# A change to a kernel

A Trainium2 kernel in raw Bass. Each change is traced through the code before it is run; then its result is given, and at the end why.

## The inputs

From the reference program:

~~~python
kernel_name = 'mk_conv_attn_hybrid_d2_conv_nchw256_r4_57004c'
~~~

The reference program's inputs, by name, type and shape:

~~~text
x: float32 [8, 64, 56, 56]
L0_conv_weight: float32 [64, 576]
L1_attn_Wq: float32 [64, 64]
L1_attn_bq: float32 [64]
L1_attn_Wk: float32 [64, 64]
L1_attn_bk: float32 [64]
L1_attn_Wv: float32 [64, 64]
L1_attn_bv: float32 [64]
L1_ffn_gate_w: float32 [64, 16]
L1_ffn_gate_b: float32 [16]
L1_ffn_w1: float32 [16, 64, 128]
L1_ffn_w2: float32 [16, 64, 128]
L1_ffn_w3: float32 [16, 128, 64]
~~~

## The kernel

This version passes the check below. Parts that the changes do not touch are left out, as marked.

~~~python
import concourse.bass as bass
from concourse import mybir
from contextlib import ExitStack
f32 = mybir.dt.float32
f32r = mybir.dt.float32r
i32 = mybir.dt.int32
u32 = mybir.dt.uint32
ALU = mybir.AluOpType
ACT = mybir.ActivationFunctionType
AX = mybir.AxisListType
BATCHES, CHANNELS, SIDE = 8, 64, 56
TOKENS = SIDE * SIDE
ROWS = 8
CHUNK = ROWS * SIDE
CHUNKS = TOKENS // CHUNK
ALL = BATCHES * CHUNKS
TILE = 112
PER = CHUNK // TILE
TILES = TOKENS // TILE
PAD = SIDE + 2
TAPS = 9
KERNEL = 3
EXPERTS, HIDDEN, TOP = 16, 128, 2
SLOTS = 128
SORTED_MOST = TOP * TOKENS // SLOTS + EXPERTS - 1
SLICE = -(-SORTED_MOST // CHUNKS)
PAIRS = SLICE // 2
SORTED_TILES = SLICE * CHUNKS
DIGIT = EXPERTS.bit_length() - 1
LAST_PAIRS = -(-(SORTED_MOST - SLICE * (CHUNKS - 1)) // 2)
ALL_PAIRS = PAIRS * (CHUNKS - 1) + LAST_PAIRS
FX_PARTS = ((0, 3), (3, PAIRS))
OCOLS = CHANNELS + 1
GN_EPS, LN_EPS = 1e-5, 1e-5
ONE = 1
ROWS_MOVED = 16 * TOP * PER
assert SLICE % 2 == 0 and TOKENS % CHUNK == 0 and 0 < LAST_PAIRS <= FX_PARTS[0][1]
LAG = {"pre": -CHUNKS, "post": 1, "experts": CHUNKS + 4}
SCATTERS = ((0,), (1, 2, 3), (4, 5, 6), (), (), (), ())
COMBINES = {5: (0, 1), 6: (2, 3), 7: (4, 5), 8: (6,)}
COMBINE_AT, COMBINED_AT = (11, 19, 22), (12, 21, 23)
LATE = ALL + 5
LAST = LATE + 2 * CHUNKS - 1
STEPS = [(2, "pre", "normed"),
         (4, "post", "attended"), (4, "post", "residual"), (4, "post", "norm2"), (4, "pre", "conv"), (4, "pre", "convolved"),
         (6, "held", "hold"), (7, "pre", "tokens"), (7, "post", "apply2"), (8, "post", "turned2"), (8, "pre", "norm1"),
         (10, "post", "gate"), (11, "post", "picked"), (12, "post", "gate_exp"), (12, "pre", "apply1"),
         (13, "post", "gates"), (14, "pre", "turned"), (21, "stats", "stats"),
         (22, "stats", "mean"), (23, "stats", "deviation"), (24, "stats", "variance"), (25, "stats", "scale")]
EXPERT_STEPS = sorted(
    (at + 5 * g, order, name, g) for g in range(PAIRS) for at, order, name in
    ((1, 1, "fx"), (3, 3, "hidden"), (3, 4, "gated"), (5, 0, "turn"), (7, 2, "down")))
NEXT_QUERIES = 0
KEYS = slice(1, CHANNELS)
MAX_FROM, MAX_TO = 2, 25
GROUP = 4
Z_AFTER = 2
PROBS = 6
SHIFT = 26
def wait_apart(engine, sem, value):
    engine.wait_ge(sem, value)
    engine.nop(nofuse=True)
def moved(count, parity):
    return (count + 1 - parity) // 2 * ROWS_MOVED
class Link:
    def __init__(self, engine, sem, start):
        self.engine, self.sem, self.start, self.count = engine, sem, start, 0
    def __call__(self, instruction, apart=False):
        instruction.then_inc(self.sem, 1)
        self.count += 1
        (wait_apart if apart else type(self.engine).wait_ge)(self.engine, self.sem, ONE + self.start + self.count)
class At:
    def __init__(self, u, c):
        self.u, self.c, self.static = u, c, isinstance(c, int)
        self.n = CHUNKS * u + c
        self.attends = 0 <= u < BATCHES
        self.ahead = self.attends and not (u == BATCHES - 1 and self.static and c == CHUNKS - 1)
        self.next_u = u + 1 if self.static and c == CHUNKS - 1 else u
        self.next_c = 0 if self.static and c == CHUNKS - 1 else c + 1
    def index(self, stage):
        return min(max(self.n - LAG[stage], 0), ALL)
    def active(self, stage):
        if stage == "held":
            return self.attends
        if stage == "stats":
            return 0 <= self.u + 2 < BATCHES
        return 0 <= self.n - LAG[stage] < ALL
    def scatters(self):
        return [CHUNKS * (self.u - 1) + c for c in SCATTERS[self.c]] if 0 <= self.u - 1 < BATCHES else []
    def combines(self):
        if self.n >= LATE:
            return [(2, ALL - 2 * CHUNKS + self.n - LATE)]
        image, place = (self.u - 3, self.c + CHUNKS) if self.c < 2 else (self.u - 2, self.c)
        chunks = COMBINES[place] if place in COMBINES and 0 <= image < BATCHES - 2 else ()
        return [(slot + 2 - len(chunks), CHUNKS * image + c) for slot, c in enumerate(chunks)]
    def stores(self):
        if self.attends:
            return [self] if self.active("experts") else []
        ends = self.n == ALL + LAG["experts"] - 1
        return [At(*divmod(n, CHUNKS)) for n in range(self.n - 1, self.n + ends) if ALL <= n < ALL + LAG["experts"]]
    def combined_before(self):
        return sum(len(At(*divmod(n, CHUNKS)).combines()) for n in range(self.n))
    def batch(self, stage):
        return (self.n - LAG[stage]) // CHUNKS
    def pair_count(self):
        return LAST_PAIRS if self.static and self.chunk("experts") == CHUNKS - 1 else PAIRS
    def pairs_before(self):
        index = self.index("experts")
        return index // CHUNKS * ALL_PAIRS + index % CHUNKS * PAIRS
    def chunk(self, stage):
        return self.index(stage) - CHUNKS * self.batch(stage)
def alone_pairs():
    bodies = [At(*divmod(n, CHUNKS)) for n in range(ALL, ALL + LAG["experts"])]
    return [(at, pair) for at in bodies for pair in range(at.pair_count())]
def expert_steps(at):
    if at.attends:
        return [(i, name, at, pair) for i, _, name, pair in EXPERT_STEPS
                if at.active("experts") and pair < at.pair_count()]
    steps, pairs = [], alone_pairs()
    here = [k for k, (mine, _) in enumerate(pairs) if mine.n == at.n]
    if here and here[-1] == len(pairs) - 1:
        here += [len(pairs) + k for k in range(3)]
    for place, k in enumerate(here):
        for name, behind in (("fx", 0), ("hidden", 1), ("gated", 1), ("down", 3), ("turn", 2)):
            if 0 <= k - behind < len(pairs):
                steps.append((1 + 4 * place, name) + pairs[k - behind])
    return steps
def iterations(engine, body):
    for n in range(-CHUNKS - 1, LAST + 1):
        body(At(*divmod(n, CHUNKS)))
def build(nc, x, conv_w, wq, bq, wk, bk, wv, bv, gate_w, gate_b, w1, w2, w3, out):
    def scratch(name, shape):
        return nc.dram_tensor(name, shape, f32, kind="Internal").ap()
    sorted_x = [scratch(f"sorted_x{p}", (2 * ALL_PAIRS * SLOTS, 2 * CHANNELS)) for p in range(2)]
    sorted_y = [scratch(f"sorted_y{p}", (2 * ALL_PAIRS * SLOTS, CHANNELS)) for p in range(2)]
    kept = scratch("kept", (ALL, TILE, PER * CHANNELS))
    x_v = x.rearrange("b c h w -> b c (h w)")
    out_v = out.rearrange("b c h w -> b c (h w)")
    ctx = ExitStack()
    with ctx:
        def sb(name, shape, dt=f32):
            return ctx.enter_context(nc.sbuf_tensor(name, shape, dt))
        def pb(name, shape, dt=f32):
            return ctx.enter_context(nc.psum_tensor(name, shape, dt))
        ident = sb("ident", [128, 128])
        pair_mean = sb("pair_mean", [128, 128])
        before = sb("before", [TILE, TILE])
        ones = sb("ones", [TILE, TILE])
        minus_half = sb("minus_half", [128, PER])
        expert_i = sb("expert_i", [TILE, EXPERTS], i32)
        expert_f = sb("expert_f", [TILE, EXPERTS])
        tile_i = sb("tile_i", [TILE, SORTED_TILES], i32)
        tile_f = sb("tile_f", [TILE, SORTED_TILES])
        not_first = sb("not_first", [TILE, EXPERTS * TILES])
        raw_w = sb("raw_w", [128, TAPS * CHANNELS])
        raw_a = sb("raw_a", [CHANNELS, 3, CHANNELS])
        wT = sb("wT", [128, 2, KERNEL, CHANNELS])
        wq_a = sb("wq_a", [CHANNELS, 2, CHANNELS])
        wk_a = sb("wk_a", [CHANNELS, 2, CHANNELS])
        wv_a = sb("wv_a", [CHANNELS, 2, CHANNELS])
        qk_hi = sb("qk_hi", [128, 128], f32r)
        qk_lo = sb("qk_lo", [128, 128], f32r)
        w_out = sb("w_out", [128, OCOLS])
        w12 = [sb(f"w12_{part}", [128, EXPERTS, 2 * HIDDEN], f32r) for part in ("hi", "lo")]
        w3s = sb("w3s", [HIDDEN, EXPERTS, CHANNELS])
        gate_s = sb("gate_s", [128, EXPERTS])
        gate_bb = sb("gate_bb", [TILE, EXPERTS])
        x_st = sb("x_st", [128, CHUNK])
        gn_stats = sb("gn_stats", [128, CHUNKS, 6])
        gn_mv = sb("gn_mv", [128, 2])
        gn_mean, gn_d, gn_q, gn_e, gn_var, gn_rstd, gn_bias = [
            sb(f"gn_{n}", [128, 1]) for n in ("mean", "d", "q", "e", "var", "rstd", "bias")]
        xh = sb("xh", [128, ROWS + 1, SIDE])
        x_now = sb("x_now", [128, CHUNK // 2])
        xg = sb("xg", [128, ROWS + 1, PAD])
        x_conv = sb("x_conv", [128, CHUNK // 2])
        tok = sb("tok", [TILE, TILES, CHANNELS])
        tok_held = sb("tok_held", [TILE, PER, CHANNELS])
        ln_s = sb("ln_s", [TILE, 4, PER])
        ln2_s = sb("ln2_s", [TILE, 4, PER])
        ln_c = sb("ln_c", [TILE, PER, CHANNELS])
        ln2_c = sb("ln2_c", [TILE, PER, CHANNELS])
        ln_q = sb("ln_q", [TILE, PER, CHANNELS])
        xn = sb("xn", [TILE, PER, 2, CHANNELS], f32r)
        k_a = [sb(f"k_a{p}", [128, TOKENS], f32r) for p in range(2)]
        v_s = [sb(f"v_s{p}", [TILE, TILES, CHANNELS]) for p in range(2)]
        q_a = sb("q_a", [128, 2, CHUNK], f32r)
        q_b = sb("q_b", [128, 2, CHUNK], f32r)
        prob = [sb(f"prob{i}", [TILE, CHUNK]) for i in range(PROBS)]
        max_part = sb("max_part", [TILE, PER, CHUNKS])
        max_neg = sb("max_neg", [TILE, PER])
        z_s = sb("z_s", [128, CHUNK])
        row_inv = sb("row_inv", [TILE, PER])
        t_now = sb("t_now", [TILE, PER, CHANNELS])
        xn2 = sb("xn2", [TILE, TILES, 2, CHANNELS], f32r)
        xn2T = sb("xn2T", [128, CHUNK])
        logit = sb("logit", [TILE, PER, EXPERTS])
        top8 = sb("top8", [TILE, PER, 8])
        top8_i = sb("top8_i", [TILE, PER, 8], u32)
        top_f = sb("top_f", [TILE, PER, TOP])
        pick1 = sb("pick1", [TILE, EXPERTS, TILES])
        pick2 = sb("pick2", [TILE, EXPERTS, TILES])
        gates = sb("gates", [TILE, 4, 2, TILES])
        gate_d = sb("gate_d", [TILE, PER])
        gate_e = sb("gate_e", [TILE, PER])
        picks = sb("picks", [TILE, EXPERTS, TILES])
        in_tile = sb("in_tile", [TILE, EXPERTS, TILES])
        upto = sb("upto", [TILE, EXPERTS, TILES])
        total_i = sb("total_i", [TILE, EXPERTS], i32)
        padded = sb("padded", [TILE, EXPERTS])
        run_end = sb("run_end", [TILE, EXPERTS])
        run_start = sb("run_start", [TILE, EXPERTS])
        tile_expert_f = sb("tile_expert_f", [TILE, SORTED_TILES])
        digit = sb("digit", [TILE, SLICE])
        digits = sb("digits", [TILE, CHUNKS, SLICE])
        code_f = sb("code_f", [TILE, CHUNKS, 2])
        codes = sb("codes", [TILE, 4, CHUNKS, 2], i32)
        slot_f = sb("slot_f", [TILE, TOP, TILES])
        slot = sb("slot", [TILE, 4, TOP, TILES], u32)
        fx = sb("fx", [SLOTS, SLICE, 2, CHANNELS])
        fxT = sb("fxT", [128, 2 * SLOTS], f32r)
        th = sb("th", [SLOTS, 2, HIDDEN])
        up = sb("up", [SLOTS, 2, HIDDEN])
        hid = sb("hid", [SLOTS, 2, HIDDEN])
        hidT = sb("hidT", [HIDDEN, 2 * SLOTS])
        fy = [sb(f"fy{p}", [SLOTS, SLICE, CHANNELS]) for p in range(2)]
        spare = (w3s[:].rearrange("p e c -> p (e c)"),
                 fx[:].rearrange("p t a c -> p (t a c)"))
        first_image = [at[:, half * CHUNK:(half + 1) * CHUNK] for at in spare for half in range(2)] + [z_s[:], xn2T[:], x_st[:]]
        got = [[sb(f"got{p}_{m}", [TILE, PER, CHANNELS]) for m in range(TOP)] for p in range(2)]
        tc = [sb(f"tc{p}", [TILE, PER, CHANNELS]) for p in range(2)]
        t_out = sb("t_out", [TILE, PER, 128])
        out_s = sb("out_s", [CHANNELS, CHUNK])
        ps_s = [pb(f"ps_s{i}", [128, 512]) for i in range(2)]
        ps_m = [pb(f"ps_m{i}", [128, 512]) for i in range(2)]
        ps_o = pb("ps_o", [128, 512])
        ps_x = pb("ps_x", [128, 512])
        ps_y = pb("ps_y", [128, 512])
        ps_z = pb("ps_z", [128, 512])
        started = ctx.enter_context(nc.semaphore("started"))
        names = """weights_in w12_in w_twice wt_done wt_ready aug_link aug_ready qk_prod_done qk_hi_ready qk_ready consts pool_chain
            w12_link w12_ready image_in w3_in x_st_in stats_done gn_link gn_mean_ready gn_mean_done gn_dev_ready gn_var_done
            gn_var_ready gn_rstd_ready gn_scale_ready xh_in xg_ready border_ready
            conv_done xconv_ready tt_done tok_ready ln_link ln_var ln_rstd xn_link xn_ready xt_done
            q_done q_ready k_ready
            qa_ready max_done max_red maxneg_ready shiftT_done shift_ready s_done p_ready pv_done
            z_ready outp_done o_link o_used t_out_dma
            ln2_link r_var r_rstd xn2_link r_xn_ready r_t_done r_t_ready logit_done r_link gates_link logit_used gate_d_ready gate_e_ready
            gate_ready picks_ready total_done total_ready rank_done rank_ready rt_link slots_ready experts_ready
            held zeroed scattered0 scattered1 fx_a_in fx_b_in fx_t_done fxT_ready h_done th_ready f_link hid_ready ht_done
            ht_ready y_done fy_ready fy_out0 fy_out1 gathered0 gathered1 tc_in0 tc_in1 c_link c_ready c_t_done out_ready
            stored""".split()
        s = {n: ctx.enter_context(nc.semaphore(n)) for n in names}
        block = ctx.enter_context(nc.Block())
        def cols(c):
            return bass.ds(c * CHUNK, CHUNK)
        def tiles(c):
            return bass.ds(c * PER, PER)
        def wide(ap, shape):
            return ap.to_broadcast(shape)
        def halo(at, half):
            return slice(1 if at.c == 0 and half == 0 else 0, ROWS if at.c == CHUNKS - 1 and half == 1 else ROWS + 1)
        def edges(n):
            return n // CHUNKS * 2 + (1 if n % CHUNKS < CHUNKS - 1 else 2)
        @block.sync
        def _(sp):
# ... lines 267 to 281 left out
            def load_halo(b, c, count):
                wait_apart(sp, s["xconv_ready"], ONE + count)
                for half in range(2):
                    rows = halo(At(b - 1, c), half)
                    first = c * ROWS - 1 + half + rows.start
                    sp.dma_start(xh[64 * half:64 * half + 64, rows, :].rearrange("p h w -> p (h w)"),
                                 x_v[b, :, bass.ds(first * SIDE, (rows.stop - rows.start) * SIDE)])\
                        .then_inc(s["xh_in"], 16)
                for half in range(2):
                    sp.dma_start(x_now[64 * half:64 * half + 64, :],
                                 x_v[b, :, bass.ds(c * CHUNK + half * (CHUNK // 2), CHUNK // 2)]).then_inc(s["xh_in"], 16)
            def load_slice(at, part):
                nxt = At(at.next_u, at.next_c) if at.static else None
                active, b, c, count = (at.active("experts"), at.batch("experts"), at.chunk("experts") + 1, PAIRS) \
                    if nxt is None else \
                    (nxt.active("experts"), nxt.batch("experts"), nxt.chunk("experts"), nxt.pair_count())
                first, last = FX_PARTS[part]
                if active and first < count:
                    if part == 0:
                        for parity in range(2):
                            wait_apart(sp, s[f"scattered{parity}"], moved((b + 1) * CHUNKS, parity))
                    if at.active("experts"):
                        wait_apart(sp, s["fx_t_done"], ONE + at.pairs_before() + min(last, at.pair_count()))
                    last = min(last, count)
                    sp.dma_start(fx[:, 2 * first:2 * last, :, :].rearrange("p t a c -> p t (a c)"),
                                 sorted_x[b % 2][bass.ds((c * SLICE + 2 * first) * SLOTS, 2 * (last - first) * SLOTS)]
                                 .rearrange("(t p) c -> p t c", p=SLOTS)).then_inc((s["fx_a_in"], s["fx_b_in"])[part], 16)
            def store_out(k):
                wait_apart(sp, s["out_ready"], ONE + k + 1)
                sp.dma_start(out_v[k // CHUNKS, :, cols(k % CHUNKS)], out_s[:]).then_inc(s["stored"], 16)
            def body(at, following=None):
                if at.active("stats") and at.u > -2:
                    n = at.n + 2 * CHUNKS
                    wait_apart(sp, s["stats_done"], ONE + n)
                    for half in range(2):
                        sp.dma_start(x_st[64 * half:64 * half + 64, :], x_v[at.u + 2, :, cols(at.c)])\
                            .then_inc(s["x_st_in"], 16)
                for _, k in at.combines():
                    if k >= 1:
                        wait_apart(sp, s["c_ready"], ONE + k - 1)
                    sp.dma_start(tc[k % 2][:].rearrange("p a c -> p (a c)"),
                                 kept[bass.ds(k, 1)].rearrange("a p c -> (a p) c")).then_inc(s[f"tc_in{k % 2}"], 16)
                if at.u == -2:
                    sp.wait_ge(s["stats_done"], ONE + CHUNKS)
                    sp.dma_start(w3s[:], w3.rearrange("e h c -> h e c")).then_inc(s["w3_in"], 16)
                    load_halo(0, 0, 0)
                if at.u == -1:
                    for pair in [at.c, at.c + 1] if at.static and at.c == CHUNKS - 1 else [at.c]:
                        wait_apart(sp, s["w12_ready"], ONE + pair)
                        for half in range(2):
                            for m, w in enumerate((w1, w2)):
                                sp.dma_start((th, up)[m][64 * half:64 * half + 64],
                                             w[bass.ds(pair * 2, 2)].rearrange("e c h -> c e h")).then_inc(s["w12_in"], 16)
                if at.active("post"):
                    r = at.index("post")
                    wait_apart(sp, s["o_used"], ONE + r + 1)
                    sp.dma_start(kept[bass.ds(r, 1)].rearrange("a p c -> (a p) c"),
                                 t_now[:].rearrange("p a c -> p (a c)")).then_inc(s["t_out_dma"], 16)
                if at.active("pre") and following is not None:
                    b, c = following
                    load_halo(b, c, at.index("pre") + 1)
                load_slice(at, 0)
                load_slice(at, 1)
                for _, k in at.combines():
                    store_out(k)
                for mine in at.stores():
                    e, b, many = mine.index("experts"), mine.batch("experts"), 2 * mine.pair_count()
                    wait_apart(sp, s["fy_ready"], ONE + mine.pairs_before() + mine.pair_count())
                    if b >= 2:
                        for parity in range(2):
                            wait_apart(sp, s[f"gathered{parity}"], moved((b - 1) * CHUNKS, parity))
                    sp.dma_start(sorted_y[b % 2][bass.ds(mine.chunk("experts") * (SLICE * SLOTS), many * SLOTS)]
                                 .rearrange("(t p) c -> p t c", p=SLOTS), fy[e % 2][:, 0:many, :]).then_inc(s[f"fy_out{e % 2}"], 16)
            for n in range(-CHUNKS - 1, LAST + 1):
                at, nxt = [At(*divmod(m, CHUNKS)) for m in (n, n + 1)]
                body(at, (nxt.u + 1, nxt.c) if n >= -CHUNKS and nxt.u + 1 < BATCHES else None)
            sp.wait_ge(s["stored"], ONE + 16 * ALL)
        @block.gpsimd
        def _(pool):
            g = nc.gpsimd
            for n in names:
                if n not in ("zeroed", "scattered0", "scattered1", "gathered0", "gathered1"):
                    g.sem_inc(s[n], 1)
            g.sem_inc(started, 1)
            pool.wait_ge(started, 1)
            chain = Link(pool, s["pool_chain"], 0)
            chain(g.memset(ident[:], 0.0))
            chain(g.affine_select(out=ident[:], in_=ident[:], compare_op=ALU.not_equal, fill=1.0, base=0,
                                  pattern=[[-1, 128]], channel_multiplier=1))
            chain(g.memset(pair_mean[:], 0.5))
            pm = pair_mean[:].rearrange("p (j k) -> p j k", k=2)
            chain(g.affine_select(out=pm, in_=pm, compare_op=ALU.is_ge, fill=0.0, base=0,
                                  pattern=[[-2, 64], [0, 2]], channel_multiplier=1))
            chain(g.affine_select(out=pm, in_=pm, compare_op=ALU.is_ge, fill=0.0, base=1,
                                  pattern=[[2, 64], [0, 2]], channel_multiplier=-1))
            chain(g.memset(ones[:], 1.0))
            chain(g.affine_select(out=before[:], in_=ones[:], compare_op=ALU.is_gt, fill=0.0, base=0,
                                  pattern=[[1, TILE]], channel_multiplier=-1))
            chain(g.memset(minus_half[:], -0.5))
            for first, last in FX_PARTS:
                for j in range(2 * (last - first)):
                    chain(g.memset(digit[:, 2 * first + j:2 * first + j + 1], float(EXPERTS ** j)))
            chain(g.iota(expert_i[:], pattern=[[1, EXPERTS]], base=0, channel_multiplier=0))
            chain(g.iota(tile_i[:], pattern=[[SLOTS, SORTED_TILES]], base=0, channel_multiplier=0))
            chain(g.tensor_copy(expert_f[:], expert_i[:]))
            chain(g.tensor_copy(tile_f[:], tile_i[:]))
            chain(g.memset(not_first[:], 1.0))
            chain(g.memset(not_first[:].rearrange("p (e t) -> p e t", t=TILES)[:, :, 0:1], 0.0))
            chain(g.memset(xg[:], 0.0))
            for p in range(2):
                chain(g.memset(v_s[p][:, :, 0:1], 1.0))
            chain(g.memset(xn[:, :, :, 0:1].bitcast(f32), 1.0))
            chain(g.memset(wq_a[:, 1, 0:1], 0.0))
            chain(g.memset(wk_a[:, 0, 0:1], 0.0))
            chain(g.memset(w_out[:], 0.0))
            for half in range(2):
                chain(g.memset(w_out[64 * half:64 * half + 1, CHANNELS:OCOLS], 1.0))
            chain(g.memset(t_out[:, :, CHANNELS:128], 0.0))
            chain(g.memset(fy[0][:], 0.0))
            g.memset(gn_q[:], 0.0).then_inc(s["consts"], 1)
            for p in range(2):
                for c in range(CHUNKS):
                    many = min(SLICE, 2 * ALL_PAIRS - c * SLICE)
                    for half in range(2):
                        g.dma_start(sorted_x[p][c * SLICE * SLOTS:(c * SLICE + many) * SLOTS, half * CHANNELS:(half + 1) * CHANNELS]
                                    .rearrange("(t p) c -> p t c", p=SLOTS), fy[0][:, 0:many, :])\
                            .then_inc(s["zeroed"], 16)
            pool.wait_ge(s["zeroed"], 4 * 16 * CHUNKS)
            def scatter(m):
                b, c = divmod(m, CHUNKS)
                wait_apart(pool, s["slots_ready"], ONE + b + 1)
                if m >= 2:
                    wait_apart(pool, s[f"scattered{m % 2}"], m // 2 * ROWS_MOVED)
                wait_apart(pool, s["r_xn_ready"], ONE + m + 1)
                if b >= 2:
                    wait_apart(pool, s["fx_a_in"], ONE + (b - 1) * CHUNKS * 16)
                    wait_apart(pool, s["fx_b_in"], ONE + (b - 1) * (CHUNKS - 1) * 16)
                for j in range(c * PER, (c + 1) * PER):
                    for k in range(TOP):
                        g.indirect_dma_start(
                            out=sorted_x[b % 2], out_offset=bass.IndirectOffsetOnAxis(ap=slot[:, b % 4, k, j:j + 1], axis=0),
                            in_=xn2[:, j, :, :].bitcast(f32).rearrange("p a c -> p (a c)"), in_offset=None).then_inc(s[f"scattered{m % 2}"], 16)
            def gather(k):
                b, c = divmod(k, CHUNKS)
                for parity in range(2):
                    wait_apart(pool, s[f"fy_out{parity}"], ONE + ((b + 1) * CHUNKS + 1 - parity) // 2 * 16)
                if k >= 1:
                    wait_apart(pool, s["c_ready"], ONE + k - 1)
                wait_apart(pool, s["slots_ready"], ONE + b + 1)
                for j in range(PER):
                    tile = c * PER + j
                    for m in range(TOP):
                        g.indirect_dma_start(
                            out=got[k % 2][m][:, j, :], out_offset=None, in_=sorted_y[b % 2],
                            in_offset=bass.IndirectOffsetOnAxis(ap=slot[:, b % 4, m, tile:tile + 1], axis=0)).then_inc(s[f"gathered{k % 2}"], 16)
            def norm1(at):
                wait_apart(pool, s["ln_var"], ONE + at.index("pre") + 1)
                g.tensor_tensor(ln_s[:, 3, :], ln_s[:, 2, :], minus_half[0:TILE, :], ALU.pow).then_inc(s["ln_rstd"], 1)
            def norm2(at):
                wait_apart(pool, s["r_var"], ONE + at.index("post") + 1)
                g.tensor_tensor(ln2_s[:, 3, :], ln2_s[:, 2, :], minus_half[0:TILE, :], ALU.pow).then_inc(s["r_rstd"], 1)
            def body(at):
                early = at.scatters() if at.c else []
                early = early[:1] if at.attends else early
                for m in early:
                    scatter(m)
                if at.active("post"):
                    norm2(at)
                if at.active("pre"):
                    norm1(at)
                for _, k in at.combines():
                    gather(k)
                for m in at.scatters()[len(early):]:
                    scatter(m)
                if at.active("stats") and at.static and at.c == CHUNKS - 1:
                    wait_apart(pool, s["gn_var_ready"], ONE + at.u + 3)
                    g.tensor_tensor(gn_rstd[:], gn_var[:], minus_half[:, 0:1], ALU.pow).then_inc(s["gn_rstd_ready"], 1)
            iterations(pool, body)
        @block.scalar
        def _(act):
            a = nc.scalar
            act.wait_ge(started, 1)
            def normed(at):
                n = at.index("pre")
                act.wait_ge(s["gn_scale_ready"], ONE + at.batch("pre") + 1)
                act.wait_ge(s["xh_in"], ONE + (n + 1) * 64)
                act.wait_ge(s["conv_done"], ONE + n)
                parts = [(slice(64 * half, 64 * half + 64), halo(at, half)) for half in range(2)] \
                    if at.c in (0, CHUNKS - 1) else [(slice(0, 128), slice(0, ROWS + 1))]
                for here, rows in parts:
                    last = a.activation(xg[here, rows, 1:1 + SIDE], xh[here, rows, :], ACT.Identity,
                                        bias=gn_bias[here, :], scale=gn_rstd[here, :])
                last.then_inc(s["xg_ready"], 1)
            def hold(at):
                wait_apart(act, s["o_used"], ONE + at.n)
                a.activation(tok_held[:], tok[:, tiles(at.c), :], ACT.Copy).then_inc(s["held"], 1)
            def tokens(at):
                n = at.index("pre")
                if at.attends:
                    act.wait_ge(s["held"], ONE + at.n + 1)
                wait_apart(act, s["tt_done"], ONE + n + 1)
                a.activation(tok[:, tiles(at.c), :].rearrange("p (h j) c -> p h j c", h=2),
                             ps_y[0:TILE, 0:PER * CHANNELS].rearrange("p (j h c) -> p h j c", j=2, h=2), ACT.Copy)\
                    .then_inc(s["tok_ready"], 1)
            def turned(at):
                n = at.index("pre")
                act.wait_ge(s["xt_done"], ONE + n + 1)
                a.activation(k_a[at.batch("pre") % 2][:, cols(at.c)], ps_y[:, 0:CHUNK], ACT.Copy).then_inc(s["k_ready"], 1)
            def turned2(at):
                r = at.index("post")
                act.wait_ge(s["r_t_done"], ONE + r + 1)
                act.wait_ge(s["logit_done"], ONE + r)
                a.activation(xn2T[:], ps_y[:, 0:CHUNK], ACT.Copy).then_inc(s["r_t_ready"], 1)
            def gate_exp(at):
                r = at.index("post")
                act.wait_ge(s["gate_d_ready"], ONE + r + 1)
                act.wait_ge(s["gate_ready"], ONE + r)
                a.activation(gate_e[:], gate_d[:], ACT.Exp).then_inc(s["gate_e_ready"], 1)
            def combined(k):
                act.wait_ge(s["c_t_done"], ONE + k + 1)
                act.wait_ge(s["stored"], ONE + k * 16)
                a.activation(out_s[:], ps_y[0:CHANNELS, 0:CHUNK], ACT.Copy).then_inc(s["out_ready"], 1)
            def expert(at, name, pair):
                f = at.pairs_before() + pair
                if name == "fx":
                    act.wait_ge(s["fx_t_done"], ONE + f + 1)
                    act.wait_ge(s["h_done"], ONE + f)
                    a.activation(fxT[:], ps_z[:, 0:2 * SLOTS], ACT.Copy).then_inc(s["fxT_ready"], 1)
                elif name == "hidden":
                    act.wait_ge(s["h_done"], ONE + f + 1)
                    act.wait_ge(s["hid_ready"], ONE + f)
                    a.activation(th[:], (ps_x if at.attends else ps_s[f % 2])[:].rearrange("p (t m h) -> p t m h", t=2, m=2)[:, :, 0, :],
                                 ACT.Tanh, scale=0.5).then_inc(s["th_ready"], 1)
                elif name == "turn":
                    act.wait_ge(s["ht_done"], ONE + f + 1)
                    act.wait_ge(s["y_done"], ONE + f)
                    a.activation(hidT[:], (ps_z if at.attends else ps_m[0])[:, 0:2 * SLOTS], ACT.Copy).then_inc(s["ht_ready"], 1)
                elif name == "down":
                    act.wait_ge(s["y_done"], ONE + f + 1)
                    if pair == 0:
                        act.wait_ge(s[f"fy_out{at.index('experts') % 2}"], ONE + at.index("experts") // 2 * 16)
                    a.activation(fy[at.index("experts") % 2][:, 2 * pair:2 * pair + 2, :],
                                 (ps_x if at.attends else ps_m[1])[:, 0:2 * CHANNELS].rearrange("p (t c) -> p t c", c=CHANNELS),
                                 ACT.Copy, scale=0.5).then_inc(s["fy_ready"], 1)
            events = {"normed": normed, "hold": hold, "tokens": tokens, "turned": turned,
                      "turned2": turned2, "gate_exp": gate_exp}
            def next_queries(n):
                act.wait_ge(s["q_done"], ONE + n + 1)
                a.activation(q_a[:, bass.ds(n % 2, 1), :].rearrange("p a c -> p (a c)"), ps_y[:, 0:CHUNK], ACT.Copy)\
                    .then_inc(s["qa_ready"], 1)
            def next_shift(n):
                wait_apart(act, s["shiftT_done"], ONE + n + 1)
                a.activation(q_a[0:1, bass.ds(n % 2, 1), :].rearrange("p a c -> p (a c)"), ps_y[0:1, 0:CHUNK], ACT.Copy)\
                    .then_inc(s["shift_ready"], 1)
            def body(at):
                experts = expert_steps(at)
                for i in range(TILES):
                    if at.attends:
                        act.wait_ge(s["s_done"], ONE + at.n * TILES + (i + 1))
                        a.activation(prob[(at.n * TILES + i) % PROBS][:], ps_s[i % 2][0:TILE, 0:CHUNK], ACT.Exp).then_inc(s["p_ready"], 1)
                    if i == Z_AFTER and at.active("post"):
                        act.wait_ge(s["pv_done"], ONE + at.index("post") * TILES + TILES)
                        act.wait_ge(s["outp_done"], ONE + at.index("post"))
                        a.activation(z_s[:], ps_o[:, 0:CHUNK], ACT.Copy).then_inc(s["z_ready"], 1)
                    for step, stage, name in STEPS:
                        if step == i and name in events and at.active(stage):
                            events[name](at)
                    for place, k in at.combines():
                        if i == COMBINED_AT[place]:
                            combined(k)
                    for step, name, mine, pair in experts:
                        if step == i:
                            expert(mine, name, pair)
                    if i == NEXT_QUERIES and at.ahead:
                        next_queries(at.n + 1)
                    if i == SHIFT and at.ahead:
                        next_shift(at.n + 1)
                if at.u == -1 and at.static and at.c == CHUNKS - 1:
                    next_queries(0)
                    next_shift(0)
            iterations(act, body)
        @block.vector
        def _(dve):
            v = nc.vector
            dve.wait_ge(started, 1)
            dve.wait_ge(s["weights_in"], ONE + 16 * 12)
            dve.wait_ge(s["consts"], ONE + 1)
            taps = raw_w[:, 0:TAPS * CHANNELS].rearrange("p (c k) -> p k c", k=TAPS)
            twice = tok[0:CHANNELS].rearrange("p t c -> p (t c)")[:, 0:6 * 128].rearrange("p (g k b c) -> p g k b c", g=2, k=KERNEL, b=2)
            minus = lambda m, many: raw_a[:, m, 0:1].to_broadcast([CHANNELS, many])
            for twin in range(2):
                v.tensor_tensor(wq_a[:, twin, KEYS], raw_a[:, 0, KEYS], minus(0, CHANNELS - 1), ALU.subtract)
                v.tensor_tensor(wk_a[:, twin, KEYS], raw_a[:, 1, KEYS], minus(1, CHANNELS - 1), ALU.subtract)
                last = v.tensor_tensor(wv_a[:, twin, KEYS], raw_a[:, 2, KEYS], minus(2, CHANNELS - 1), ALU.subtract)
            last.then_inc(s["aug_ready"], 1)
            for m in range(TAPS):
                row, at_col = m // KERNEL, m % KERNEL
                v.tensor_copy(twice[:, row // 2, at_col, 1 if row else 0, :], taps[0:CHANNELS, m, :])
            v.memset(twice[:, 1, :, 0, :], 0.0).then_inc(s["w_twice"], 1)
            dve.wait_ge(s["wt_done"], ONE + 1)
            v.tensor_copy(wT[:].rearrange("p g k c -> p (g k c)"), ps_x[:, 0:6 * CHANNELS]).then_inc(s["wt_ready"], 1)
            dve.wait_ge(s["qk_prod_done"], ONE + 1)
            v.tensor_copy(w_out[:, 0:CHANNELS], ps_y[:, 128:128 + CHANNELS])
            v.tensor_scalar(qk_hi[:], ps_y[:, 0:128], 0.125, None, ALU.mult).then_inc(s["qk_hi_ready"], 1)
            dve.wait_ge(s["qk_hi_ready"], ONE + 1)
            v.scalar_tensor_tensor(out=qk_lo[:], in0=ps_y[:, 0:128], scalar=0.125, in1=qk_hi[:].bitcast(f32),
                                   op0=ALU.mult, op1=ALU.subtract).then_inc(s["qk_ready"], 1)
            def expert_weights(pair):
                dve.wait_ge(s["w12_in"], ONE + (pair + 1) * 4 * 16)
                for m, raw in enumerate((th, up)):
                    hi, lo = [part[:, bass.ds(pair * 2, 2), m * HIDDEN:(m + 1) * HIDDEN] for part in w12]
                    v.tensor_copy(hi, raw[:]).then_inc(s["w12_link"], 1)
                    dve.wait_ge(s["w12_link"], ONE + pair * 2 + m + 1)
                    last = v.tensor_tensor(lo, raw[:], hi.bitcast(f32), ALU.subtract)
                last.then_inc(s["w12_ready"], 1)
                dve.wait_ge(s["w12_ready"], ONE + pair + 1)
            def layer_norm(link, source, var_sem, ln_c, ln_s):
                link(v.tensor_reduce(ln_s[:, 0, :], source, AX.X, ALU.add))
                link(v.tensor_scalar(ln_s[:, 1, :], ln_s[:, 0, :], 1.0 / CHANNELS, None, ALU.mult))
                link(v.tensor_tensor(ln_c[:], source, ln_s[:, 1, :].unsqueeze(2).to_broadcast([TILE, PER, CHANNELS]),
                                     ALU.subtract))
                link(v.tensor_tensor(ln_q[:], ln_c[:], ln_c[:], ALU.mult))
                link(v.tensor_reduce(ln_s[:, 1, :], ln_q[:], AX.X, ALU.add))
                v.tensor_scalar(ln_s[:, 2, :], ln_s[:, 1, :], 1.0 / CHANNELS, LN_EPS, ALU.mult, ALU.add)\
                    .then_inc(s[var_sem], 1)
            def stats(at):
                n = at.n + 2 * CHUNKS
                if at.u == -2:
                    dve.wait_ge(s["image_in"], ONE + CHUNKS * 32)
                    for c in range(CHUNKS):
                        v.bn_stats(gn_stats[:, c, :], first_image[c]).then_inc(s["stats_done"], 1)
# ... lines 613 to 615 left out
                if not (at.static and at.c == CHUNKS - 1):
                    return
                b = at.u + 2
                wait_apart(dve, s["stats_done"], ONE + (b + 1) * CHUNKS)
                v.bn_aggr(gn_mv[:], gn_stats[:].rearrange("p a b -> p (a b)")).then_inc(s["gn_mean_ready"], 1)
            def last_of_image(event):
                return lambda at: event(at.u + 2) if at.static and at.c == CHUNKS - 1 else None
            def deviation(b):
                link = Link(dve, s["gn_link"], b * 4)
                dve.wait_ge(s["gn_mean_done"], ONE + b + 1)
                link(v.tensor_copy(gn_mean[:], ps_y[:, 0:1]))
                link(v.tensor_tensor(gn_d[:], gn_mv[:, 0:1], gn_mean[:], ALU.subtract))
                link(v.tensor_tensor(gn_q[:], gn_d[:], gn_d[:], ALU.mult))
                v.tensor_tensor(gn_e[:], gn_mv[:, 1:2], gn_q[:], ALU.add).then_inc(s["gn_dev_ready"], 1)
            def scale(b):
                link = Link(dve, s["gn_link"], b * 4 + 3)
                dve.wait_ge(s["gn_var_done"], ONE + b + 1)
                v.tensor_scalar(gn_var[:], ps_y[:, 1:2], GN_EPS, None, ALU.add).then_inc(s["gn_var_ready"], 1)
                dve.wait_ge(s["gn_rstd_ready"], ONE + b + 1)
                link(v.tensor_tensor(gn_q[:], gn_mean[:], gn_rstd[:], ALU.mult))
                v.tensor_scalar(gn_bias[:], gn_q[:], -1.0, None, ALU.mult).then_inc(s["gn_scale_ready"], 1)
            def border(at):
                n = at.index("pre")
                if at.c in (0, CHUNKS - 1):
                    dve.wait_ge(s["conv_done"], ONE + n)
                    edge = xg[0:64, 0:1, :] if at.c == 0 else xg[64:128, ROWS:ROWS + 1, :]
                    v.memset(edge, 0.0).then_inc(s["border_ready"], 1)
            def conv(at):
                n = at.index("pre")
                dve.wait_ge(s["conv_done"], ONE + n + 1)
                dve.wait_ge(s["tt_done"], ONE + n)
                v.tensor_tensor(x_conv[:], ps_z[:, 0:CHUNK // 2], x_now[:], ALU.add)\
                    .then_inc(s["xconv_ready"], 1)
            def norm1(at):
                n = at.index("pre")
                dve.wait_ge(s["tok_ready"], ONE + n + 1)
                layer_norm(Link(dve, s["ln_link"], n * 5), tok[:, tiles(at.c), :], "ln_var", ln_c, ln_s)
# ... lines 653 to 663 left out
            def next_queries(n):
                dve.wait_ge(s["qa_ready"], ONE + n + 1)
                here = bass.ds(n % 2, 1)
                flat = lambda ap: ap.rearrange("p a c -> p (a c)")
                v.tensor_tensor(flat(q_b[:, here, :]), ps_y[:, 0:CHUNK], flat(q_a[:, here, :]).bitcast(f32), ALU.subtract)\
                    .then_inc(s["q_ready"], 1)
            def reduces(n, which):
                for m in which:
                    dve.wait_ge(s["max_done"], ONE + n * TILES + (m + 1))
                    v.tensor_reduce(max_part[:, m % PER, m // PER:m // PER + 1],
                                    ps_m[m % 2][0:TILE, 0:CHUNK], AX.X, ALU.max).then_inc(s["max_red"], 1)
            def max_total(n):
                dve.wait_ge(s["max_red"], ONE + (n + 1) * TILES)
                dve.wait_ge(s["shiftT_done"], ONE + n)
                v.tensor_reduce(max_neg[:], max_part[:], AX.X, ALU.max, negate=True).then_inc(s["maxneg_ready"], 1)
# ... lines 679 to 692 left out
            def norm2(at):
                r = at.index("post")
                dve.wait_ge(s["o_used"], ONE + r + 1)
                layer_norm(Link(dve, s["ln2_link"], r * 5), t_now[:], "r_var", ln2_c, ln2_s)
# ... lines 697 to 728 left out
            def gates_of(at):
                r, b, here = at.index("post"), at.batch("post"), tiles(at.chunk("post"))
                link = Link(dve, s["gates_link"], r * 2)
                dve.wait_ge(s["gate_e_ready"], ONE + r + 1)
                link(v.tensor_scalar(gate_d[:], gate_e[:], 1.0, None, ALU.add))
                link(v.reciprocal(gates[:, b % 4, 0, here], gate_d[:]))
                v.tensor_tensor(gates[:, b % 4, 1, here], gate_e[:], gates[:, b % 4, 0, here], ALU.mult)\
                    .then_inc(s["gate_ready"], 1)
            flat3 = lambda t: t[:].rearrange("p e t -> p (e t)")
            def route_pick(b):
                dve.wait_ge(s["gate_ready"], ONE + (b + 1) * CHUNKS)
                v.tensor_tensor(picks[:], pick1[:], pick2[:], ALU.add).then_inc(s["picks_ready"], 1)
            def route_total(b, link):
                dve.wait_ge(s["total_done"], ONE + b + 1)
                v.tensor_copy(flat3(in_tile), ps_y[0:TILE, 0:EXPERTS * TILES]).then_inc(s["total_ready"], 1)
                dve.wait_ge(s["total_ready"], ONE + b + 1)
            def route_rank(b, link):
                link(v.tensor_tensor_scan(flat3(upto), not_first[:], flat3(in_tile), 0.0, ALU.mult, ALU.add))
                link(v.tensor_scalar(total_i[:], upto[:, :, TILES - 1], float(SLOTS - 1), None, ALU.add))
                link(v.tensor_tensor(upto[:], upto[:], in_tile[:], ALU.subtract))
                dve.wait_ge(s["rank_done"], ONE + b + 1)
                v.tensor_tensor(flat3(upto), flat3(upto), ps_y[0:TILE, 0:EXPERTS * TILES], ALU.add).then_inc(s["rank_ready"], 1)
                dve.wait_ge(s["rank_ready"], ONE + b + 1)
            def route_runs(b, link):
                shift = SLOTS.bit_length() - 1
                link(v.tensor_scalar(total_i[:], total_i[:], shift, shift, ALU.arith_shift_right, ALU.arith_shift_left))
                link(v.tensor_copy(padded[:], total_i[:]))
                link(v.tensor_tensor_scan(run_end[:], ones[:, 0:EXPERTS], padded[:], 0.0, ALU.mult, ALU.add))
                link(v.tensor_tensor(run_start[:], run_end[:], padded[:], ALU.subtract))
            def route_start(b, link):
                link(v.tensor_tensor(upto[:], upto[:], run_start[:].unsqueeze(2).to_broadcast([TILE, EXPERTS, TILES]), ALU.add))
            def route_slot(b, link, m):
                link(v.tensor_tensor(picks[:], (pick1, pick2)[m][:], upto[:], ALU.mult))
                link(v.tensor_reduce(slot_f[:, m, :], picks[:].rearrange("p e t -> p t e"), AX.X, ALU.add))
            def route_slots(b, link):
                v.tensor_copy(slot[:, b % 4, :, :], slot_f[:]).then_inc(s["slots_ready"], 1)
                dve.wait_ge(s["slots_ready"], ONE + b + 1)
# ... lines 766 to 780 left out
            ROUTE = {15: route_total, 16: route_rank, 17: route_runs, 18: route_start, 19: lambda b, l: route_slot(b, l, 0),
# ... lines 782 to 784 left out
            def expert(at, name, pair):
                f = at.pairs_before() + pair
                if name == "gated":
                    dve.wait_ge(s["th_ready"], ONE + f + 1)
                    both = (ps_x if at.attends else ps_s[f % 2])[:].rearrange("p (t m h) -> p t m h", t=2, m=2)
                    v.scalar_tensor_tensor(out=up[:], in0=th[:], scalar=1.0, in1=both[:, :, 0, :],
                                           op0=ALU.add, op1=ALU.mult).then_inc(s["f_link"], 1)
                    dve.wait_ge(s["f_link"], ONE + f + 1)
                    dve.wait_ge(s["ht_done"], ONE + f)
                    v.tensor_tensor(hid[:], up[:], both[:, :, 1, :], ALU.mult).then_inc(s["hid_ready"], 1)
            def combine(k):
                b, c = divmod(k, CHUNKS)
                dve.wait_ge(s[f"gathered{k % 2}"], (k // 2 + 1) * ROWS_MOVED)
                dve.wait_ge(s[f"tc_in{k % 2}"], ONE + (k // 2 + 1) * 16)
# ... lines 799 to 811 left out
            def body(at):
# ... lines 813 to 817 left out
                for i in range(TILES):
# ... lines 819 to 822 left out
                    for step, stage, name in STEPS:
                        if step == i and name in events and at.active(stage):
                            events[name](at)
                    for place, k in at.combines():
                        if i == COMBINE_AT[place]:
                            combine(k)
# ... lines 829 to 849 left out
        def _(pe):
# ... lines 851 to 880 left out
            def shift(n):
                pe.wait_ge(s["maxneg_ready"], ONE + n + 1)
                for j in range(PER):
                    last = t.transpose(ps_y[:, j * TILE:(j + 1) * TILE],
                                       max_neg[:, j:j + 1].to_broadcast([TILE, 128]), ident[0:TILE, 0:TILE])
                last.then_inc(s["shiftT_done"], 1)
# ... lines 887 to 898 left out
            def weigh(n, u, first):
                if first == 0:
                    pe.wait_ge(s["z_ready"], ONE + n)
                for i in range(first, first + GROUP):
                    pe.wait_ge(s["p_ready"], ONE + n * TILES + (i + 1))
                    side = 64 * (i % 2)
                    t.matmul(ps_o[side:side + CHANNELS, 0:CHUNK], v_s[u % 2][:, i, :], prob[(n * TILES + i) % PROBS][:],
                             start=(i < 2), stop=(i >= TILES - 2)).then_inc(s["pv_done"], 1)
            class Bank:
                def __init__(self):
                    self.readers = []
                def take(self, *readers):
                    for name, count in self.readers:
                        wait_apart(pe, s[name], ONE + count)
                    self.readers = list(readers)
# ... lines 914 to 928 left out
            def tokens(at):
                n = at.index("pre")
                bank_y.take(("tok_ready", n + 1))
                wait_apart(pe, s["xconv_ready"], ONE + n + 1)
                for j in range(2):
                    last = t.transpose(ps_y[0:TILE, j * 128:(j + 1) * 128], x_conv[:, j * TILE:(j + 1) * TILE], ident[:])
                last.then_inc(s["tt_done"], 1)
            def turned(at):
                n = at.index("pre")
                bank_y.take(("k_ready", n + 1))
                pe.wait_ge(s["xn_ready"], ONE + n + 1)
                for j in range(PER):
                    last = t.transpose(ps_y[:, j * TILE:(j + 1) * TILE],
                                       xn[:, j, :, :].bitcast(f32).rearrange("p a b -> p (a b)"),
                                       ident[0:TILE, 0:TILE])
                last.then_inc(s["xt_done"], 1)
            def queries(n, u, c):
                bank_y.take(("q_ready", n + 1))
                pe.wait_ge(s["k_ready"], ONE + n + 1)
                t.matmul(ps_y[:, 0:CHUNK], qk_hi[:], k_a[u % 2][:, cols(c)], start=True, stop=False)
                t.matmul(ps_y[:, 0:CHUNK], qk_lo[:], k_a[u % 2][:, cols(c)], start=False, stop=True).then_inc(s["q_done"], 1)
            def attended(at):
                r = at.index("post")
                bank_y.take(("o_used", r + 1))
                pe.wait_ge(s["z_ready"], ONE + r + 1)
                for j in range(PER):
                    last = t.matmul(ps_y[0:TILE, j * OCOLS:(j + 1) * OCOLS], z_s[:, j * TILE:(j + 1) * TILE], w_out[:],
                                    start=True, stop=True)
                last.then_inc(s["outp_done"], 1)
            def turned2(at):
                r = at.index("post")
                bank_y.take(("r_t_ready", r + 1))
                wait_apart(pe, s["r_xn_ready"], ONE + r + 1)
                for j in range(PER):
                    last = t.transpose(ps_y[:, j * TILE:(j + 1) * TILE], xn2[:, at.chunk("post") * PER + j, :, :].bitcast(f32).rearrange("p a c -> p (a c)"), ident[0:TILE, 0:TILE])
                last.then_inc(s["r_t_done"], 1)
            def gate(at):
                r = at.index("post")
                bank_y.take(("logit_used", r + 1))
                for j in range(PER):
                    last = t.matmul(ps_y[0:TILE, j * EXPERTS:(j + 1) * EXPERTS], xn2T[:, j * TILE:(j + 1) * TILE],
                                    gate_s[:], start=True, stop=True)
                last.then_inc(s["logit_done"], 1)
            def combined(k):
                bank_y.take(("out_ready", k + 1))
                wait_apart(pe, s["c_ready"], ONE + k + 1)
                for j in range(PER):
                    last = t.transpose(ps_y[:, j * TILE:(j + 1) * TILE], t_out[:, j, :], ident[0:TILE, 0:TILE])
                last.then_inc(s["c_t_done"], 1)
            def mean(at):
                if at.static and at.c == CHUNKS - 1:
                    b = at.u + 2
                    bank_y.take(("gn_var_ready", b + 1))
                    pe.wait_ge(s["gn_mean_ready"], ONE + b + 1)
                    t.matmul(ps_y[:, 0:1], pair_mean[:], gn_mv[:, 0:1], start=True, stop=True).then_inc(s["gn_mean_done"], 1)
            def variance(at):
                if at.static and at.c == CHUNKS - 1:
                    b = at.u + 2
                    pe.wait_ge(s["gn_dev_ready"], ONE + b + 1)
                    t.matmul(ps_y[:, 1:2], pair_mean[:], gn_e[:], start=True, stop=True).then_inc(s["gn_var_done"], 1)
            flat_picks = picks[:].rearrange("p e t -> p (e t)")
            def route_total(b):
                bank_y.take(("total_ready", b + 1))
                pe.wait_ge(s["picks_ready"], ONE + b + 1)
                t.matmul(ps_y[0:TILE, 0:EXPERTS * TILES], ones[:], flat_picks, start=True, stop=True).then_inc(s["total_done"], 1)
            def route_rank(b):
                bank_y.take(("rank_ready", b + 1))
                t.matmul(ps_y[0:TILE, 0:EXPERTS * TILES], before[:], flat_picks, start=True, stop=True).then_inc(s["rank_done"], 1)
# ... lines 997 to 1046 left out
            def body(at):
                pre, post = (at.index(n) for n in ("pre", "post"))
                if at.n <= ALL:
                    bank_x.readers = [("fy_ready", at.pairs_before())]
                    bank_z.readers = [("ht_ready", at.pairs_before()), ("xconv_ready", pre)]
                if at.n == ALL:
                    for bank in bank_h:
                        bank.readers = [("p_ready", ALL * TILES)]
                    for bank in (bank_turn, bank_down):
                        bank.readers = [("max_red", ALL * TILES)]
                bank_y.readers = [] if at.attends and at.c else \
                    [("k_ready", pre), ("logit_used", post), ("out_ready", at.combined_before()),
# ... lines 1059 to 1063 left out
                for i in range(TILES):
# ... lines 1065 to 1079 left out
                    for step, stage, name in STEPS:
                        if step == i and name in events and at.active(stage):
                            events[name](at)
                    for place, k in at.combines():
                        if i == COMBINED_AT[place]:
                            combined(k)
# ... lines 1086 to 1101 left out
def max_reach(i):
    return min(TILES, max(0, -(-(i - MAX_FROM + 1) * TILES // (MAX_TO - MAX_FROM))))
INPUTS = ["x", "L0_conv_weight", "L1_attn_Wq", "L1_attn_bq", "L1_attn_Wk", "L1_attn_bk", "L1_attn_Wv", "L1_attn_bv",
          "L1_ffn_gate_w", "L1_ffn_gate_b", "L1_ffn_w1", "L1_ffn_w2", "L1_ffn_w3"]
def kernel(**inputs):
# ... lines 1107 to 1111 left out
    for name in INPUTS:
        a = np.ascontiguousarray(inputs[name])
        arrays[f"in_{name}"] = a
        args.append(nc.dram_tensor(f"in_{name}", a.shape, mybir.dt.from_np(a.dtype), kind="ExternalInput").ap())
    args.append(nc.dram_tensor("out_x", (BATCHES, CHANNELS, SIDE, SIDE), f32, kind="ExternalOutput").ap())
    build(nc, *args)
    return run_bass_kernel_spmd(nc, [arrays], core_ids=[0]).results[0]["out_x"]
~~~

## The check

Each version is built for the chip and then run in the instruction-level simulator with its race detector on. The run must end, and the outputs must be finite and agree with the reference within bounds. A version can fail by a data race, a semaphore race, a deadlock, NaN or inf, wrong values, a read of memory that it has not written, or a refusal by the build. The simulator fills memory that was never written with NaN and refuses most reads of bytes that still belong to an earlier tile.

## Change 1, to the kernel above

~~~diff
--- before.py
+++ after.py
@@ -89,7 +89,7 @@
         return [CHUNKS * (self.u - 1) + c for c in SCATTERS[self.c]] if 0 <= self.u - 1 < BATCHES else []
     def combines(self):
         if self.n >= LATE:
-            return [(2, ALL - 2 * CHUNKS + self.n - LATE)]
+            return [(2, ALL - 2 * CHUNKS + self.n - LATE)] if self.n <= LAST else []
         image, place = (self.u - 3, self.c + CHUNKS) if self.c < 2 else (self.u - 2, self.c)
         chunks = COMBINES[place] if place in COMBINES and 0 <= image < BATCHES - 2 else ()
         return [(slot + 2 - len(chunks), CHUNKS * image + c) for slot, c in enumerate(chunks)]
@@ -449,7 +449,7 @@
                     norm2(at)
                 if at.active("pre"):
                     norm1(at)
-                for _, k in at.combines():
+                for _, k in At(*divmod(at.n + 1, CHUNKS)).combines():
                     gather(k)
                 for m in at.scatters()[len(early):]:
                     scatter(m)
~~~

### Trace

1. Inventory.
 - Hunk 1: `combines()` returns an empty list for n > LAST.
 - Hunk 2: Pool's `body` issues `gather(k)` for the combines of body n+1. It touches `got`, `sorted_y`, `slot`, `gathered0/1`, and waits on `fy_out0/1`, `c_ready` and `slots_ready`. Combines, `tc` loads and stores keep their bodies.

2. Constants: CHUNKS=7, ALL=56, LATE=61, LAST=74, PER=4, ROWS_MOVED=16·2·4=128, experts lag 11.

3. Is each k gathered exactly once? Pool runs n from -8 to 74 and now asks for n+1, from -7 to 75. Body -8 itself has no combines, because `0 <= image` fails. At n=74 the query is 75, where the old formula would give k=42+14=56, outside 56 chunks; hunk 1 returns []. At 74 itself k=42+13=55. `combined_before` sums only bodies below n, so it is unchanged for n up to 74. All 56 chunks are gathered once, in ascending order.

4. Are the expert results ready? Image b's last chunk runs experts at 7b+6+11=7(b+2)+3, body (b+2,3). Its first combine is at (b+2,5), so its gather is now at (b+2,4). `gather` still waits for `fy_out` of both parities at `((b+1)*CHUNKS + 1 - parity)//2*16`. For b=0 that is 4 and 3 stores. Sync issues the last one at the end of body (2,3), so the wait is satisfiable without anything later from Pool.

5. The tail is tighter. Image 6 (k=42) combines at n=61, so it is gathered at n=60. Its expert chunk 48 runs at n=59, but with `attends` false `stores()` at n=60 yields body 59. Does Sync's body 60 reach that store while Pool blocks? It has no combine there, no active "post", and `load_slice` waits for `scattered` of image 7, whose scatters Pool issued at n=56 to 58. The store's `gathered` wait for b=6 needs 35 chunks, long done. No cycle. Image 7 (k=49) is gathered at n=67; the stores of 65 and 66 are both issued at n=66 by the `ends` term.

6. Is `got` overwritten too early? `if k >= 1: wait_apart(pool, s["c_ready"], ONE + k - 1)` demands combines 0..k-2, the last user of `got[k % 2]`. For k=3, issued at (2,5), it demands combines 0 and 1, which run on Vector in that body at steps 11 and 19. Inner lines of combine are left out; PE takes `c_ready >= ONE+k+1` as permission to read `t_out` of chunk k, so the printed use treats it as the end of combine.

7. Does Pool now block something those combines need? At (2,5), `norm2` and `norm1` precede the gathers, and SCATTERS[5] is empty. At (2,6) gathers 4 and 5 wait for combines 2 and 3, steps 11 and 19; Pool's `gn_rstd` follows, and Vector needs it only in "scale", step 25. At (3,0) gather 6 waits for combines through 4, at step 11; then scatter of chunk 0 follows, whose `slots_ready` comes from routing steps 15 and later. The `tc` loads wait only on combines k-2 as well. No engine waits for a later Pool instruction, so the suspected deadlock closes.

8. Can `gathered` waits be met by a mixture? The Trainium skill warns that two DMAs in flight on one semaphore can fill the count. Gathers k and k+2 share one, but k+2 waits for combine k, which waits for `(k // 2 + 1) * ROWS_MOVED`. The full 128 of k has therefore arrived first. `fy_out` is similar: "down" of e+2 waits for the count of store e before refilling `fy`, so its store cannot start early.

9. `sorted_y[b % 2]`: a store for b≥2 waits for `moved((b - 1) * CHUNKS, parity)`, all gathers through image b-2. These now occur earlier, which only helps. `slot[:, b % 4]` is guarded by `slots_ready`; image b+4 is routed far later than (b+3,0).

10. Shapes, operands and space are unchanged. Every body uses Python integers, so `At(*divmod(at.n + 1, CHUNKS))` is well formed.

11. The riskiest new access is gather k+2 into `got` in the same body as combine k; the `c_ready` wait closes it. The nearest hang, at n=60, closes by Sync's store in that body. Forecast: the version should pass.

Verdict before the run: it passes the check (chance of passing: 91 in 100).

### Result

The version passed the check.

## Why change 1 passed

A near version deadlocked:

~~~text
DeadlockException: Deadlock detected!
simulate(): machine quiescent with 5 timeline(s) still parked — deadlock:
  Core 0: PL is stuck at I-6240 (EventSemaphore, just after kernel.py:434): fy_out0 (Sem195) is 449 and must be >= 513. Everything found on this core that adds to it has run; SP I-1975 (DMACopy, kernel.py:353) is the last in program order.
  Core 0: SP is stuck at I-55412 (EventSemaphore, just after kernel.py:311): barrier_Pool_Activation_PE_DVE_SP_release (Sem97) is 0 and must be >= 1. PL I-55415 (EventSemaphore) would add 4, but comes 23 instructions after I-6240, where PL is stuck.
[cut]
~~~

From that version to this one:

~~~diff
--- before.py
+++ after.py
@@ -90,5 +90,5 @@
     def combines(self):
         if self.n >= LATE:
-            return [(2, ALL - 2 * CHUNKS + self.n - LATE)]
+            return [(2, ALL - 2 * CHUNKS + self.n - LATE)] if self.n <= LAST else []
         image, place = (self.u - 3, self.c + CHUNKS) if self.c < 2 else (self.u - 2, self.c)
         chunks = COMBINES[place] if place in COMBINES and 0 <= image < BATCHES - 2 else ()
~~~

The place most likely to break is the end of Pool's loop. `iterations` runs to LAST = 61 + 14 - 1 = 74, and the last body now asks for the combines of body 75. Unguarded, that gives k = 56 - 14 + 75 - 61 = 56, although the last chunk is 55. `gather(56)` has b = 8 and waits for `fy_out0` at 1 + (9·7 + 1)//2·16 = 513. The 56 stores add 28·16 to parity 0, so it stops at 1 + 448 = 449. The near version's message prints exactly these two numbers and says everything that adds to the semaphore has run. `if self.n <= LAST else []` is the only differing line, and it makes that query empty. SP was stuck only at the closing barrier, behind Pool.

The rule comes from the code and the message: a wait above the total of all increments never ends. For real chunks the early gathers hold. Image b's last store is issued by body (b+2,3) while images attend, and its first gather is at (b+2,4). For image 6, Sync issues the store in body 60 itself. `got` reuse is held by `wait_apart(pool, s["c_ready"], ONE + k - 1)`.

The trace in hindsight. The forecast was right. Step 3 decided it: it computed k = 56 for body 75 and named hunk 1 as what empties the query, though it did not follow the unguarded case to the 513 wait. Steps 4 to 9 close the real risks of the earlier gathers, and their numbers recount correctly. Step 6 rests partly on left-out lines of combine, inferring from PE's use that `c_ready` marks its end; the result fits that. Step 7 takes the routing order from partly printed lines. The pass settles the doubt at n = 60 for the simulator; a run on the chip is not run.

To carry over. When a loop body is changed to work on the next iteration's items, evaluate that query at the loop's last trip, and compare each resulting wait with the total its semaphore can ever reach.
